# A change to a kernel

A Trainium2 kernel in Tile for eight cores. Each change is traced through the code before it is run; then its result is given, and at the end why.

## The inputs

From the reference program:

~~~python
kernel_name = 'mk_seq_preln_d1_jaxref_r4_0fe826'
_drawn_inputs = setup_float32
def setup_float32(seed: int=0):
    np.random.seed(seed)
    _w = jnp.asarray
    def _L0_attn_setup():
        import jax, jax.numpy as jnp
        import numpy as np
        N_HEADS = 16
        key = jax.random.key(0)
        ks = jax.random.split(key, 6)
        B, C, E = (2, 512, 256)
        s = 1.0 / np.sqrt(E)
        return {'x': jax.random.normal(ks[0], (B, C, E), jnp.float32), 'Wq': jax.random.normal(ks[1], (E, E), jnp.float32) * s, 'Wk': jax.random.normal(ks[2], (E, E), jnp.float32) * s, 'Wv': jax.random.normal(ks[3], (E, E), jnp.float32) * s, 'Wo': jax.random.normal(ks[4], (E, E), jnp.float32) * s, 'bo': jnp.zeros((E,), jnp.float32)}
    _L0_attn_in = _L0_attn_setup()
    def _L0_ffn_setup():
        import jax, jax.numpy as jnp
        import numpy as np
        BLOCK_SIZE = 32
        FP6_E2M3_MAX = 7.5
        def _build_fp6_e2m3_grid():
            vals = set()
            for bits in range(64):
                s = bits >> 5 & 1
                e = bits >> 3 & 3
                m = bits & 7
                v = m / 8.0 if e == 0 else (1.0 + m / 8.0) * 2.0 ** (e - 1)
                vals.add(-v if s else v)
            return np.array(sorted(vals), dtype=np.float32)
        _GRID = jnp.asarray(_build_fp6_e2m3_grid())
        def _nearest_on_grid(x, grid):
            idx = jnp.clip(jnp.searchsorted(grid, x), 0, grid.shape[0] - 1)
            idx_lo = jnp.maximum(idx - 1, 0)
            v_hi = grid[idx]
            v_lo = grid[idx_lo]
            return jnp.where(jnp.abs(x - v_lo) <= jnp.abs(x - v_hi), v_lo, v_hi)
        def _mx_quantize(t, eps=1e-30):
            rows, K = t.shape
            blocks = t.reshape(rows, K // BLOCK_SIZE, BLOCK_SIZE)
            scales = jnp.maximum(jnp.max(jnp.abs(blocks), axis=-1) / FP6_E2M3_MAX, eps)
            q = _nearest_on_grid(blocks / scales[..., None], _GRID)
            return (q, scales)
        key = jax.random.key(0)
        k1, k2, k3 = jax.random.split(key, 3)
        x = jax.random.normal(k1, (8, 2048, 256), dtype=jnp.float32)
        weight = jax.random.normal(k2, (256, 256), dtype=jnp.float32) * 0.02
        bias = jax.random.normal(k3, (256,), dtype=jnp.float32) * 0.02
        return {'x': x, 'weight': weight, 'bias': bias}
    _L0_ffn_in = _L0_ffn_setup()
    _d = {'L0_attn_x': _L0_attn_in['x'], 'L0_attn_Wq': _L0_attn_in['Wq'], 'L0_attn_Wk': _L0_attn_in['Wk'], 'L0_attn_Wv': _L0_attn_in['Wv'], 'L0_attn_Wo': _L0_attn_in['Wo'], 'L0_attn_bo': _L0_attn_in['bo'], 'L0_ffn_weight': _L0_ffn_in['weight'], 'L0_ffn_bias': _L0_ffn_in['bias']}
    _x0 = _d['L0_attn_x']
    _d['L0_attn_x'] = jax.random.normal(jax.random.fold_in(jax.random.key(0), 1), (4, 2048, 256), dtype=_x0.dtype)
    del _x0
    return _d
def setup_float32(seed=0):
    import zlib
    import numpy as np
    out = dict(_drawn_inputs(seed))
    spreads = {'L0_attn_bo': (0.0, 0.1)}
    factors = {'L0_ffn_bias': 2.938}
    for name, (base, spread) in spreads.items():
        noise = np.random.default_rng([zlib.crc32(name.encode()), seed]).standard_normal(out[name].shape)
        drawn = base * np.exp(spread * noise) if base else spread * noise
        out[name] = jnp.asarray(drawn.astype(out[name].dtype))
    for name, factor in factors.items():
        out[name] = (out[name] * factor).astype(out[name].dtype)
    return out
def setup_inputs():
    return {k: jnp.asarray(v).astype(jnp.bfloat16) for k, v in setup_float32(0).items()}
~~~

## The kernel

This version passes the check below.

~~~python
from concourse import mybir
import concourse.bass as bass
from concourse.kernels.custom_comms.mesh import tile_mesh_allgather_device
A = mybir.AluOpType
F = mybir.dt.float32
B = mybir.dt.bfloat16
I = mybir.dt.int32
AF = mybir.ActivationFunctionType
X = mybir.AxisListType.X
ET = mybir.EngineType
GROUPS = [list(range(8))]
NT = 16
EPS = 1e-5
VW = 18
CHUNKS = [[0, 1], [2, 3], [4, 5], [6], [7]]
LAG = 3
def input_shard_spec():
    return {"L0_attn_x": (("core_a", "core_b"), None, None)}
def kernel(tc, ins, outs):
    nc = tc.nc
    out = outs[0]
    x = ins["L0_attn_x"]
    wts = {n: ins["L0_attn_W" + n] for n in "qkvo"}
    wf, bo, bf = ins["L0_ffn_weight"], ins["L0_attn_bo"], ins["L0_ffn_bias"]
    with (
        tc.sbuf_pool(name="cst", bufs=1) as cp,
        tc.sbuf_pool(name="wk", bufs=2) as wp,
        tc.psum_pool(name="ps", bufs=1) as pp,
        tc.manual_schedule(engines={ET.PE, ET.Activation, ET.DVE}),
    ):
        xall = cp.tile([128, NT, 256], B, name="xall")
        xv = x[0].rearrange("(t r) e -> r t e", r=128)
        w = {n: cp.tile([128, 2, 256], B, name="w" + n) for n in "qkvo"}
        wfs = cp.tile([128, 2, 256], B, name="wfs")
        nc.sync.dma_start(out=xall[:, 0:2, :], in_=xv[:, 0:2, :])
        nc.scalar.dma_start(out=xall[:, 2:4, :], in_=xv[:, 2:4, :])
        nc.sync.dma_start(out=w["k"][:], in_=wts["k"].rearrange("(k p) n -> p k n", p=128))
        nc.scalar.dma_start(out=w["q"][:], in_=wts["q"].rearrange("(k p) n -> p k n", p=128))
        nc.sync.dma_start(out=xall[:, 4:8, :], in_=xv[:, 4:8, :])
        nc.scalar.dma_start(out=w["v"][:], in_=wts["v"].rearrange("(k p) n -> p k n", p=128))
        nc.sync.dma_start(out=w["o"][:], in_=wts["o"].rearrange("(k p) n -> p k n", p=128))
        nc.sync.dma_start(out=xall[:, 8:16, :], in_=xv[:, 8:16, :])
        nc.sync.dma_start(out=wfs[:], in_=wf.rearrange("(k p) n -> p k n", p=128))
        bo1 = cp.tile([1, 256], B, name="bo1")
        nc.sync.dma_start(out=bo1[:], in_=bo[:].rearrange("(o n) -> o n", o=1))
        bf1 = cp.tile([1, 256], B, name="bf1")
        nc.sync.dma_start(out=bf1[:], in_=bf[:].rearrange("(o n) -> o n", o=1))
        par = nc.sync.snap(nc.sync.partition_id() % 2)
        qoff = nc.tensor.snap(nc.tensor.partition_id() % 2 * 64)
        moff = nc.gpsimd.snap(nc.gpsimd.partition_id() % 2 * 64)
        xq = cp.tile([128, 8, 256], B, name="xq")
        xqv = x[0].rearrange("(u b h r) e -> b r h u e", b=2, h=2, r=64)
        for b in range(2):
            nc.sync.dma_start(out=xq[64 * b : 64 * b + 64, :, :], in_=xqv[b][:, bass.ds(par, 1), :, :])
        ident = cp.tile([128, 128], B, name="ident")
        nc.gpsimd.memset(ident[:], 0.0)
        nc.gpsimd.affine_select(out=ident[:], in_=ident[:], compare_op=A.not_equal, fill=1.0, base=0,
                                pattern=[[-1, 128]], channel_multiplier=1)
        pm = cp.tile([128, 2], F, name="pm")
        it = cp.tile([128, 1], I, name="it")
        nc.gpsimd.iota(it[:], pattern=[[0, 1]], base=0, channel_multiplier=1)
        nc.vector.tensor_scalar(it[:], it[:], 4, 1, op0=A.logical_shift_right, op1=A.bitwise_and)
        nc.vector.tensor_copy(pm[:, 1:2], it[:])
        nc.vector.tensor_scalar(pm[:, 0:1], pm[:, 1:2], -1.0, 1.0, op0=A.mult, op1=A.add)
        epsc = cp.tile([128, 1], F, name="epsc")
        nc.vector.memset(epsc[:], EPS)
        tri = cp.tile([128, 128], B, name="tri")
        nc.gpsimd.memset(tri[:], 1.0)
        nc.gpsimd.affine_select(out=tri[:], in_=tri[:], compare_op=A.is_ge, fill=0.0, base=0,
                                pattern=[[1, 128]], channel_multiplier=-1)
        mask = cp.tile([128, 64], B, name="mask")
        nc.gpsimd.tensor_copy(mask[:], tri[:, bass.ds(moff, 64)])
        ones = cp.tile([1, 128], B, name="ones")
        nc.gpsimd.memset(ones[:], 1.0)
        vaug = cp.tile([128, NT, 16, VW], B, name="vaug")
        nc.gpsimd.memset(vaug[:, 0:4, :, 16:18], 1.0)
        phs = []
        for i in range(6):
            ph = cp.tile([128, 2, 2, 2, 128], B, name=f"ph{i}")
            nc.gpsimd.memset(ph[:, :, :, :, 0:64], 0.0)
            phs.append(ph)
        nc.gpsimd.memset(vaug[:, 4:16, :, 16:18], 1.0)
        xnT = cp.tile([128, 2, NT * 128], B, name="xnT")
        kT = cp.tile([128, 2, NT * 128], B, name="kT")
        qT = cp.tile([128, 2, 2, 1024], B, name="qT")
        xT4 = xnT[:].rearrange("p e (t r) -> p e t r", r=128)
        def stats(g):
            st = wp.tile([128, 4, 6], F, name="st")
            mv = wp.tile([128, 4, 2], F, name="mv", bufs=3)
            for i in range(4):
                nc.vector.bn_stats(st[:, i], xall[:, 4 * g + i])
            for i in range(4):
                nc.vector.bn_aggr(mv[:, i], st[:, i])
            return mv
        def normed(g, mv, rs):
            xn = wp.tile([128, 4, 256], B, name="xn")
            for i in range(4):
                nc.vector.tensor_scalar(xn[:, i], xall[:, 4 * g + i], mv[:, i, 0:1], rs[:, i : i + 1],
                                        op0=A.subtract, op1=A.mult)
            return xn
        def transposed(g, xn):
            tp = pp.tile([128, 2, 512], B, name="tp", tag="m", bufs=1)
            for i in range(4):
                for e in range(2):
                    nc.tensor.transpose(tp[:, e, 128 * i : 128 * i + 128],
                                        xn[:, i, 128 * e : 128 * e + 128], ident[:])
            return tp
        def k_mm(g, m, ps):
            cs = slice(512 * g, 512 * g + 512)
            for e in range(2):
                nc.tensor.matmul(ps, lhsT=w["k"][:, e, 128 * m : 128 * m + 128], rhs=xnT[:, e, cs],
                                 start=e == 0, stop=e == 1)
        def q_mm(g, m, ps):
            for e in range(2):
                nc.tensor.matmul(ps, lhsT=w["q"][:, e, 128 * m : 128 * m + 128],
                                 rhs=xT4[:, e, 4 * g : 4 * g + 4, bass.ds(qoff, 64)], start=e == 0, stop=e == 1)
        def q_evac(g, hp, ms, ps):
            nc.vector.tensor_scalar(qT[:, hp, ms, 256 * g : 256 * g + 256], ps, pm[:, hp : hp + 1], None, op0=A.mult)
        def v_mm(g, t2, ps):
            for i in range(2):
                t = 4 * g + 2 * t2 + i
                for e in range(2):
                    nc.tensor.matmul(ps[:, i], lhsT=xnT[:, e, 128 * t : 128 * t + 128], rhs=w["v"][:, e],
                                     start=e == 0, stop=e == 1)
        def v_evac(g, t2, ps):
            t = 4 * g + 2 * t2
            nc.vector.tensor_copy(vaug[:, t : t + 2, :, 0:16], ps.rearrange("p t (h d) -> p t h d", d=16))
        def first_stage():
            cs = slice(0, 512)
            mv = stats(0)
            rs = wp.tile([128, 4], F, name="rs")
            nc.scalar.activation(rs[:], mv[:, :, 1], AF.Sqrt, bias=epsc[:])
            nc.vector.reciprocal(rs[:], rs[:])
            dummy = wp.tile([128, 1], F, name="dummy")
            nc.scalar.activation(dummy[:], epsc[:], AF.Exp)
            xn = normed(0, mv, rs)
            tp = transposed(0, xn)
            nc.vector.tensor_copy(xnT[:, 0, cs], tp[:, 0])
            nc.scalar.copy(xnT[:, 1, cs], tp[:, 1])
            psk = pp.tile([128, 2, 512], F, name="psk0", tag="s", bufs=3)
            psq = pp.tile([128, 2, 512], F, name="psq0", tag="s", bufs=3)
            k_mm(0, 0, psk[:, 0])
            q_mm(0, 0, psq[:, 0, 0:256])
            nc.scalar.copy(kT[:, 0, cs], psk[:, 0])
            k_mm(0, 1, psk[:, 1])
            q_mm(0, 1, psq[:, 1, 0:256])
            nc.scalar.copy(kT[:, 1, cs], psk[:, 1])
            mv1 = stats(1)
            q_evac(0, 0, 0, psq[:, 0, 0:256])
            vh, t = newton_start(mv1[:, :, 1], 4)
            rs1 = wp.tile([128, 4], F, name="rs")
            newton_end(rs1[:], vh, t, 4)
            q_evac(0, 1, 0, psq[:, 0, 0:256])
            q_evac(0, 0, 1, psq[:, 1, 0:256])
            q_evac(0, 1, 1, psq[:, 1, 0:256])
            return mv1, rs1
        def newton_start(var, n):
            vh = wp.tile([128, n], F, name=f"rs_v{n}")
            nc.vector.tensor_scalar(vh[:], var, 1.0, EPS, op0=A.mult, op1=A.add)
            t = wp.tile([128, n], I, name=f"rs_t{n}")
            nc.vector.tensor_single_scalar(t[:], vh[:].bitcast(I), 1, op=A.logical_shift_right)
            nc.vector.tensor_scalar(t[:], t[:], -1.0, 1597463007.0, op0=A.mult, op1=A.add)
            return vh, t
        def newton_end(y, vh, t, n):
            cur = t[:].bitcast(F)
            for i in range(2):
                a = wp.tile([128, n], F, name=f"rs_a{n}")
                nc.gpsimd.tensor_tensor(a[:], cur, cur, op=A.mult)
                nc.gpsimd.tensor_tensor(a[:], a[:], vh[:], op=A.mult)
                nc.gpsimd.tensor_scalar(a[:], a[:], -0.5, 1.5, op0=A.mult, op1=A.add)
                nc.gpsimd.tensor_tensor(y, cur, a[:], op=A.mult)
                cur = y
        def values(g):
            for t2 in range(2):
                ps = pp.tile([128, 2, 256], F, name="psv", tag="m", bufs=1)
                v_mm(g, t2, ps[:])
                yield 0, True, True
                v_evac(g, t2, ps[:])
        def stage_in(g, mv=None, rs=None):
            if mv is None:
                st = wp.tile([128, 4, 6], F, name="st")
                mv = wp.tile([128, 4, 2], F, name="mv", bufs=3)
                for i in range(4):
                    nc.vector.bn_stats(st[:, i], xall[:, 4 * g + i])
                    if i == 1:
                        yield 0, False, False
                for i in range(4):
                    nc.vector.bn_aggr(mv[:, i], st[:, i])
                rs = wp.tile([128, 4], F, name="rs")
                vh, t = newton_start(mv[:, :, 1], 4)
                newton_end(rs[:], vh, t, 4)
                yield 2500, False, False
            xn = normed(g, mv, rs)
            yield 0, True, False
            tp = transposed(g, xn)
            yield 0, True, True
            nc.vector.tensor_copy(xnT[:, :, 512 * g : 512 * g + 512], tp[:])
            for m in range(2):
                ps = pp.tile([128, 512], F, name="psk", tag="m", bufs=1)
                k_mm(g, m, ps[:])
                yield 0, True, True
                nc.vector.tensor_copy(kT[:, m, 512 * g : 512 * g + 512], ps[:])
            psq = pp.tile([128, 2, 256], F, name="psq", tag="m", bufs=1)
            for m in range(2):
                q_mm(g, m, psq[:, m])
            yield 0, True, True
            for hp in range(2):
                q_evac(g, hp, slice(0, 2), psq[:])
            scored.add(g)
            yield from values(g)
        scored = {0}
        def scales(v, rs75, tag):
            bm = wp.tile([128, 8], F, name=tag + "bm")
            nc.vector.tensor_reduce(bm[:], v.rearrange("p (b k) -> p b k", k=32), axis=X, op=A.max,
                                    apply_absolute_value=True)
            return bm
        def quantize(eng, v, bm, rs, rs75, xd, tag):
            sc = wp.tile([128, 8], F, name=tag + "sc")
            nc.vector.tensor_scalar(sc[:], bm[:], rs75, 1e-30, op0=A.mult, op1=A.max)
            ri = wp.tile([128, 8], F, name=tag + "ri")
            nc.vector.reciprocal(ri[:], sc[:])
            if rs is not None:
                nc.vector.tensor_scalar(ri[:], ri[:], rs, None, op0=A.mult)
            t = wp.tile([128, 256], F, name=tag + "t")
            nc.vector.tensor_tensor(t[:].rearrange("p (b k) -> p b k", k=32), v.rearrange("p (b k) -> p b k", k=32),
                                    ri[:].unsqueeze(2).broadcast_to([128, 8, 32]), op=A.mult)
            c = wp.tile([128, 256], F, name=tag + "c")
            nc.vector.tensor_single_scalar(c[:].bitcast(I), t[:].bitcast(I), 0x7F800000, op=A.bitwise_and)
            nc.vector.tensor_scalar(c[:], c[:], 1.0, 1.5 * 2.0**20, op0=A.max, op1=A.mult)
            u = wp.tile([128, 256], F, name=tag + "u")
            eng.tensor_tensor(u[:], t[:], c[:], op=A.add)
            eng.tensor_tensor(u[:], u[:], c[:], op=A.subtract)
            eng.tensor_tensor(xd.rearrange("p (b k) -> p b k", k=32), u[:].rearrange("p (b k) -> p b k", k=32),
                              sc[:].unsqueeze(2).broadcast_to([128, 8, 32]), op=A.mult)
        wdT = cp.tile([128, 2, 256], B, name="wdT")
        xres = cp.tile([128, 8, 256], F, name="xres")
        bfb = cp.tile([128, 256], F, name="bfb")
        def stage_w():
            ps = pp.tile([128, 2, 256], F, name="psb", tag="m", bufs=1)
            nc.tensor.matmul(ps[:, 0], lhsT=ones[:], rhs=bo1[:], start=True, stop=True)
            nc.tensor.matmul(ps[:, 1], lhsT=ones[:], rhs=bf1[:], start=True, stop=True)
            yield 0, True, True
            bob = cp.tile([128, 256], F, name="bob")
            nc.vector.tensor_copy(bob[:], ps[:, 0])
            nc.vector.tensor_copy(bfb[:], ps[:, 1])
            wvs = []
            for m in range(2):
                wv = wp.tile([128, 256], F, name="wv")
                nc.gpsimd.tensor_copy(wv[:], wfs[:, m])
                wvs.append(wv)
            nc.gpsimd.tensor_tensor(xres[:], xq[:], bob[:].unsqueeze(1).broadcast_to([128, 8, 256]), op=A.add)
            wds = []
            yield 1500, False, False
            for m in range(2):
                wd = wp.tile([128, 256], B, name="wd")
                quantize(nc.gpsimd, wvs[m][:], scales(wvs[m][:], None, "qw"), None, 1.0 / 7.5, wd[:], "qw")
                wds.append(wd)
                yield 2000, m == 1, False
            yield 4000, True, False
            for m in range(2):
                tp = pp.tile([128, 2, 128], B, name="tpw", tag="m", bufs=1)
                for e in range(2):
                    nc.tensor.transpose(tp[:, e], wds[m][:, 128 * e : 128 * e + 128], ident[:])
                yield 0, True, True
                nc.vector.tensor_copy(wdT[:, :, 128 * m : 128 * m + 128], tp[:])
        every = cp.tile([128, 8, 8, 256], B, name="every")
        ov = out.rearrange("n (u b h r) e -> u b r n h e", u=8, b=2, h=2, r=64)
        ctxs = [cp.tile([128, 256], B, name=f"ctxs{i}") for i in range(8)]
        def ctx_T(u, e, cT):
            tp = pp.tile([128, 128], B, name="tpc1", tag="m", bufs=1)
            nc.tensor.transpose(tp[:], ctxs[u][:, 128 * e : 128 * e + 128], ident[:])
            nc.vector.tensor_copy(cT[:, e], tp[:])
        def wo_mm(cT):
            ps = pp.tile([128, 256], F, name="pso", tag="m", bufs=1)
            for e in range(2):
                nc.tensor.matmul(ps[:], lhsT=cT[:, e], rhs=w["o"][:, e], start=e == 0, stop=e == 1)
            return ps
        def post_in(u, ps):
            x1 = wp.tile([128, 256], F, name="x1")
            nc.vector.tensor_tensor(x1[:], ps[:], xres[:, u], op=A.add)
            st = wp.tile([128, 6], F, name="st2")
            mv = wp.tile([128, 2], F, name="mv2")
            nc.vector.bn_stats(st[:], x1[:])
            nc.vector.bn_aggr(mv[:], st[:])
            return x1, mv
        def biased(x1):
            x1b = wp.tile([128, 256], F, name="x1b", bufs=3)
            nc.gpsimd.tensor_tensor(x1b[:], x1[:], bfb[:], op=A.add)
            return x1b
        def centred(x1, mv):
            xc = wp.tile([128, 256], F, name="xc")
            nc.vector.tensor_scalar(xc[:], x1[:], mv[:, 0:1], None, op0=A.subtract)
            return xc, scales(xc[:], None, "qx")
        def post_out(u, xd, x1b, tail):
            tp = pp.tile([128, 2, 128], B, name="tpx", tag="m", bufs=1)
            for e in range(2):
                nc.tensor.transpose(tp[:, e], xd[:, 128 * e : 128 * e + 128], ident[:])
            yield 0, True, True
            xT = wp.tile([128, 2, 128], B, name="xT")
            nc.vector.tensor_copy(xT[:], tp[:])
            ps = pp.tile([128, 256], F, name="psf", tag="m", bufs=1)
            for e in range(2):
                nc.tensor.matmul(ps[:], lhsT=xT[:, e], rhs=wdT[:, e], start=e == 0, stop=e == 1)
            yield 0, True, True
            mine = wp.tile([128, 256], B, name="mine")
            nc.vector.tensor_tensor(mine[:], ps[:], x1b[:], op=A.add)
            tile_mesh_allgather_device(tc, every[:, u], mine[:], "R p f -> S p R f", replica_groups=GROUPS)
            for b in range(2):
                for h in range(2):
                    eng = nc.sync if (b == 0 or not tail) else nc.scalar
                    eng.dma_start(out=ov[u, b][:, :, h, :],
                                  in_=every[64 * b : 64 * b + 64, u].rearrange("r (n h) e -> r n h e", h=2)[:, :, h, :])
        def post(u):
            cT = wp.tile([128, 2, 128], B, name="cT")
            tp = pp.tile([128, 2, 128], B, name="tpc", tag="m", bufs=1)
            for e in range(2):
                nc.tensor.transpose(tp[:, e], ctxs[u][:, 128 * e : 128 * e + 128], ident[:])
            yield 0, True, True
            nc.vector.tensor_copy(cT[:], tp[:])
            ps = wo_mm(cT)
            yield 0, True, True
            x1, mv = post_in(u, ps)
            rs = wp.tile([128, 2], F, name="rs2")
            vh, t = newton_start(mv[:, 1:2], 1)
            newton_end(rs[:, 0:1], vh, t, 1)
            nc.gpsimd.tensor_scalar(rs[:, 1:2], rs[:, 0:1], 1.0 / 7.5, 0.0, op0=A.mult, op1=A.add)
            x1b = biased(x1)
            xc, bm = centred(x1, mv)
            yield 2500, False, False
            xd = wp.tile([128, 256], B, name="xd")
            quantize(nc.gpsimd, xc[:], bm, rs[:, 0:1], rs[:, 1:2], xd[:], "qx")
            yield 4500, True, False
            yield from post_out(u, xd, x1b, False)
        cT_tail = cp.tile([128, 2, 128], B, name="cT_tail")
        def tail_a(u):
            ctx_T(u, 0, cT_tail)
            yield 0, True, False
        def tail_b(u):
            ctx_T(u, 1, cT_tail)
            x1, mv = post_in(u, wo_mm(cT_tail))
            x1b = biased(x1)
            rs = wp.tile([128, 2], F, name="rs2")
            nc.scalar.activation(rs[:, 0:1], mv[:, 1:2], AF.Sqrt, bias=epsc[:])
            xc, bm = centred(x1, mv)
            nc.vector.reciprocal(rs[:, 0:1], rs[:, 0:1])
            nc.vector.tensor_scalar(rs[:, 1:2], rs[:, 0:1], 1.0 / 7.5, None, op0=A.mult)
            xd = wp.tile([128, 256], B, name="xd")
            quantize(nc.vector, xc[:], bm, rs[:, 0:1], rs[:, 1:2], xd[:], "qx")
            yield from post_out(u, xd, x1b, True)
        rounds = []
        for c, qts in enumerate(CHUNKS):
            nq = len(qts)
            for m in range(2):
                hc = 128 * nq
                pieces = [("half", hc)]
                for hp in range(2):
                    full = []
                    for t in range(2 * qts[-1] + 1):
                        f = min(q for q in qts if 2 * q >= t)
                        full.append(("full", 128 * (qts[-1] + 1 - f), hp, t, f))
                    pieces += sorted(full, key=lambda s: -s[1] if nq > 1 else -s[3])
                if c == 0:
                    pieces = pieces[1:] + pieces[:1]
                cur = []
                n0 = len(rounds)
                for p in pieces + [None]:
                    if p is None or sum(q[1] for q in cur) + p[1] > 512:
                        rounds.append(dict(c=c, m=m, qts=qts, pieces=cur, cols=sum(q[1] for q in cur)))
                        cur = []
                    cur.append(p)
                rounds[n0]["first"] = True
                rounds[-1]["last"] = True
        phc = [0]
        def emit_S(rd):
            m, qts = rd["m"], rd["qts"]
            rd["S"] = [pp.tile([128, 2, 512], F, name="S", tag="s", bufs=3) for _ in range(2)]
            mm, col = [], 0
            for p in rd["pieces"]:
                if p[0] == "half":
                    for hp in range(2):
                        for q in qts:
                            mm.append((hp, 2 * q + 1, col, 128 * q + 64, 64))
                            col += 64
                else:
                    _, n, hp, t, f = p
                    mm.append((hp, t, col, 128 * f, n))
                    col += n
            for hp, t, col, q0, n in mm:
                for s in range(4):
                    nc.tensor.matmul(
                        rd["S"][s // 2][:, s % 2, col : col + n],
                        lhsT=kT[32 * s : 32 * s + 32, m, 128 * t : 128 * t + 128],
                        rhs=qT[32 * s : 32 * s + 32, hp, m, q0 : q0 + n],
                        start=True, stop=True, skip_group_check=True)
        def runs(rd):
            out, col = [], 0
            for p in rd["pieces"]:
                if p[0] == "half" or not out or out[-1][0] == "half":
                    out.append([p[0], col, 0])
                out[-1][2] += p[1]
                col += p[1]
            return out
        def emit_exp(rd):
            nq = len(rd["qts"])
            rd["P"], rd["H"] = [], []
            for pr in range(2):
                S = rd["S"][pr]
                rd["P"].append(wp.tile([128, 2, 512], B, name="P", bufs=10))
                for kind, c0, n in runs(rd):
                    if kind == "half":
                        rd["H"].append(phs[phc[0] % len(phs)])
                        phc[0] += 1
                        nc.scalar.activation(
                            rd["H"][pr][:, :, :, 0:nq, 64:128],
                            S[:, :, c0 : c0 + n].rearrange("p s (h q k) -> p s h q k", h=2, q=nq),
                            AF.Exp, scale=1.0 / 16.0)
                    else:
                        nc.scalar.activation(rd["P"][pr][:, :, c0 : c0 + n], S[:, :, c0 : c0 + n],
                                             AF.Exp, scale=1.0 / 16.0)
        def emit_masks(rd):
            eng = nc.vector if rd["c"] else nc.gpsimd
            nq = len(rd["qts"])
            for pr in range(2):
                col = 0
                for p in rd["pieces"]:
                    if p[0] == "half":
                        for s in range(2):
                            pv = rd["H"][pr][:, s, :, 0:nq, 64:128]
                            eng.tensor_tensor(
                                pv, pv, mask[:].unsqueeze(1).unsqueeze(1).broadcast_to([128, 2, nq, 64]), op=A.mult)
                    elif p[3] == 2 * p[4]:
                        pv = rd["P"][pr][:, :, col : col + 64]
                        eng.tensor_tensor(pv, pv, mask[:].unsqueeze(1).broadcast_to([128, 2, 64]), op=A.mult)
                    col += p[1]
        ctx_of = {}
        def emit_PV(rd):
            c, m, qts = rd["c"], rd["m"], rd["qts"]
            nq = len(qts)
            first, last = rd.get("first", False), rd.get("last", False)
            if first:
                ctx_of[0] = pp.tile([128, nq, 8, 17], F, name="ctx", tag="ctx", bufs=1)
            ctx = ctx_of[0]
            todo = []
            for s in range(4):
                col = 0
                for p in rd["pieces"]:
                    if p[0] == "half":
                        for hp in range(2):
                            for i, q in enumerate(qts):
                                todo.append((i, 2 * s + hp, 2 * q + 1, rd["H"][s // 2][:, s % 2, hp, i, :]))
                    else:
                        for k in range(p[1] // 128):
                            lhsT = rd["P"][s // 2][:, s % 2, col + 128 * k : col + 128 * k + 128]
                            todo.append((p[4] - qts[0] + k, 2 * s + p[2], p[3], lhsT))
                    col += p[1]
            for i, hh, t, lhsT in todo:
                nc.tensor.matmul(ctx[:, i, hh, :], lhsT=lhsT, rhs=vaug[:, t, 8 * m + hh, 0:17],
                                 start=first, stop=last, skip_group_check=True)
                first = False
            if last:
                ri = wp.tile([128, nq, 8], F, name="ri")
                nc.vector.reciprocal(ri[:], ctx[:, :, :, 16])
                for i, q in enumerate(qts):
                    nc.vector.tensor_tensor(
                        ctxs[q][:, 128 * m : 128 * m + 128].rearrange("p (h d) -> p h d", d=16), ctx[:, i, :, 0:16],
                        ri[:, i].unsqueeze(2).broadcast_to([128, 8, 16]), op=A.mult)
                if c == len(CHUNKS) - 1:
                    bg.append(Bg((tail_b if m else tail_a)(qts[0])))
                elif m == 1:
                    for q in qts:
                        bg.append(Bg(post(q)))
        class Bg:
            def __init__(self, gen):
                self.gen, self.ready, self.bank = gen, 0, True
        bg = []
        clock = [0.0]
        holder = [None]
        def step(item):
            try:
                delay, item.bank, hold = next(item.gen)
                item.ready = clock[0] + delay
                holder[0] = item if hold else (None if holder[0] is item else holder[0])
                return True
            except StopIteration:
                if holder[0] is item:
                    holder[0] = None
                bg.remove(item)
                return False
        def run_bg(steps):
            for _ in range(steps):
                for item in list(bg):
                    if item.ready <= clock[0] and (holder[0] in (None, item) or not item.bank):
                        step(item)
                        break
                else:
                    return
        mv1, rs1 = first_stage()
        stages = {0: Bg(values(0)), 1: Bg(stage_in(1, mv1, rs1)), 2: Bg(stage_in(2)), 3: Bg(stage_in(3))}
        for g in (1, 2, 3):
            stages[g].bank = False
        bg += [stages[1], stages[0]]
        at_start = {1: [stages[2], Bg(stage_w())], 2: [stages[3]]}
        def finish_holder(but):
            while holder[0] not in (None, but):
                step(holder[0])
        def pv(rd):
            item = stages.get(rd["c"])
            if item in bg:
                finish_holder(item)
                while step(item):
                    pass
            emit_PV(rd)
        for r, rd in enumerate(rounds):
            bg[0:0] = at_start.pop(rd["c"], [])
            item = stages.get(rd["c"])
            if item and rd["c"] not in scored:
                finish_holder(item)
                while rd["c"] not in scored:
                    step(item)
            emit_S(rd)
            emit_exp(rd)
            if r >= 2:
                emit_masks(rounds[r - 2])
            if r >= LAG:
                pv(rounds[r - LAG])
            clock[0] += 2 * (2 * rd["cols"] * 0.833 + 60)
            run_bg(1 if rd["c"] and any(i in bg for i in stages.values()) else 2)
        while len(bg):
            clock[0] += 1e6
            run_bg(1)
        for rd in rounds[-2:]:
            emit_masks(rd)
        for rd in rounds[-LAG:]:
            emit_PV(rd)
        while bg:
            clock[0] += 1e6
            run_bg(1)
~~~

## The check

Each version is built for the chip and then run in the instruction-level simulator with its race detector on. The run must end, and the outputs must be finite and agree with the reference within bounds. A version can fail by a data race, a semaphore race, a deadlock, NaN or inf, wrong values, a read of memory that it has not written, or a refusal by the build. The simulator fills memory that was never written with NaN and refuses most reads of bytes that still belong to an earlier tile. Tile gives a tile its slot at its first write; tiles of one tag take their slots in the order in which the code first writes them, while other ready work may be reordered; a deadlock over slots is found when the kernel is built.

## Change 1, to the kernel above

~~~diff
--- before.py
+++ after.py
@@ -250,6 +250,7 @@
                 wvs.append(wv)
             nc.gpsimd.tensor_tensor(xres[:], xq[:], bob[:].unsqueeze(1).broadcast_to([128, 8, 256]), op=A.add)
             wds = []
+            scored.add("res")
             yield 1500, False, False
             for m in range(2):
                 wd = wp.tile([128, 256], B, name="wd")
@@ -263,6 +264,7 @@
                     nc.tensor.transpose(tp[:, e], wds[m][:, 128 * e : 128 * e + 128], ident[:])
                 yield 0, True, True
                 nc.vector.tensor_copy(wdT[:, :, 128 * m : 128 * m + 128], tp[:])
+            scored.add("wd")
         every = cp.tile([128, 8, 8, 256], B, name="every")
         ov = out.rearrange("n (u b h r) e -> u b r n h e", u=8, b=2, h=2, r=64)
         ctxs = [cp.tile([128, 256], B, name=f"ctxs{i}") for i in range(8)]
@@ -311,6 +313,8 @@
                     eng.dma_start(out=ov[u, b][:, :, h, :],
                                   in_=every[64 * b : 64 * b + 64, u].rearrange("r (n h) e -> r n h e", h=2)[:, :, h, :])
         def post(u):
+            while "res" not in scored:
+                yield 1000, True, False
             cT = wp.tile([128, 2, 128], B, name="cT")
             tp = pp.tile([128, 2, 128], B, name="tpc", tag="m", bufs=1)
             for e in range(2):
@@ -330,6 +334,8 @@
             xd = wp.tile([128, 256], B, name="xd")
             quantize(nc.gpsimd, xc[:], bm, rs[:, 0:1], rs[:, 1:2], xd[:], "qx")
             yield 4500, True, False
+            while "wd" not in scored:
+                yield 1000, True, False
             yield from post_out(u, xd, x1b, False)
         cT_tail = cp.tile([128, 2, 128], B, name="cT_tail")
         def tail_a(u):
@@ -486,10 +492,13 @@
                     holder[0] = None
                 bg.remove(item)
                 return False
-        def run_bg(steps):
+        def run_bg(steps, again):
+            done = []
             for _ in range(steps):
                 for item in list(bg):
-                    if item.ready <= clock[0] and (holder[0] in (None, item) or not item.bank):
+                    if (item.ready <= clock[0] and (holder[0] in (None, item) or not item.bank)
+                            and (again or item not in done)):
+                        done.append(item)
                         step(item)
                         break
                 else:
@@ -524,14 +533,14 @@
             if r >= LAG:
                 pv(rounds[r - LAG])
             clock[0] += 2 * (2 * rd["cols"] * 0.833 + 60)
-            run_bg(1 if rd["c"] and any(i in bg for i in stages.values()) else 2)
+            run_bg(2, rd["c"] == 0)
         while len(bg):
             clock[0] += 1e6
-            run_bg(1)
+            run_bg(1, True)
         for rd in rounds[-2:]:
             emit_masks(rd)
         for rd in rounds[-LAG:]:
             emit_PV(rd)
         while bg:
             clock[0] += 1e6
-            run_bg(1)
+            run_bg(1, True)
~~~

### Trace

1. Hunks in order.
   - `stage_w` adds `"res"` to `scored` after the `xres` write.
   - `stage_w` adds `"wd"` after the last `wdT` copy.
   - `post` spins on `"res"` before `cT` and tag `m`.
   - `post` spins on `"wd"` before `post_out`.
   - `run_bg` gains `again`; with it False, an item steps once per call.
   - The round loop always asks for two steps, with repeats only in chunk 0. The drain loops pass True.
   - No shape, tag, index or semaphore changes. What moves is the code order of background work on PE, DVE and GPSIMD, and so the turns on tag `m` (`bufs=1`) and the two-slot `wk` tags.

2. Names. `scored = {0}` is a kernel-level set, bound before any generator body runs, so both closures find it. The strings do not disturb `rd["c"] not in scored`, which tests integers. Both calls of `run_bg` outside the round loop now carry the second argument, and `finish_holder` and `pv` call `step` directly.

3. Round counts.
   - Chunk 0 has pieces 256,128,128 | 256,128,128 | 256, which is 3 rounds per m: r0-r5.
   - Chunk 1 totals 3328 columns, 7 per m: r6-r19.
   - Chunk 2 totals 5376, 11 per m: r20-r41.
   - Chunk 3 has 27 pieces of 128, 7 per m: r42-r55.
   - Chunk 4 has 31, 8 per m: r56-r71.
   - A full round adds 1826 to `clock`, a 256-column round 973.
   - With `LAG = 3`, posts 0 and 1 arrive at r8, 2 and 3 at r22, 4 and 5 at r44, 6 at r58, and `tail_a` at r66.

4. First trips, r0-r5. The call is `run_bg(2, True)`, the old behaviour. Stage 1 takes two steps in each of r0, r1 and r2, ending with `scored.add(1)` and its first `v_mm` held. At r3 `pv` finishes that holder, then `values(0)`. `bg` is empty by r3's `run_bg`.

5. r6-r10, where the order first differs. `bg` is [S2, W].
   - r6: S2 half of its stats; W writes `psb`, holder W.
   - r7: S2 ends its stats without `m` (bank False); W reads `psb`, writes `xres`, adds `"res"`, frees the holder.
   - r8: S2 is short of 2500; W quantizes `wd` 0; P0 finds `"res"`, transposes into `tpc`, holds.
   - r9: S2 runs `normed`, no PSUM; P0 copies `cT` and fills `pso`.
   - r10: S2 wants the bank and is blocked; W quantizes `wd` 1; P0 runs `post_in` and frees the holder.

   Can two `m` tiles be open at once? Every `m` tile left open at a yield is under a `True, True` yield. Steps taken with bank False are only `bn_stats` with `bn_aggr` and `newton_start`/`newton_end`, `normed`, and `quantize` with its `scales`, none of which writes tag `m`. The test `holder[0] in (None, item) or not item.bank` closes it.

6. Middle trips.
   - r11: S2 transposes and holds. It moves one step per round through r17, when it ends.
   - r12: P0, bank False, quantizes `xd` (2799 elapsed against 2500).
   - r15: `scored.add(2)`, well before r20 needs it.
   - r17: W takes its empty 4000 yield.
   - r18: P0 spins on `"wd"` with no hold; P1 opens `tpc`.
   - r19: P1 fills `pso`.
   - r20: S3 is inserted in front and steps; W is ready but blocked; P1 runs `post_in`.
   - r21: W opens `tpw` 0.
   - r22: W goes on; P1 quantizes its `xd`.
   - r23: S3 runs `normed`; W makes the last copy and adds `"wd"`.
   - r24-r30: S3 holds, adding 3 at r28, long before r42.
   - r30: P0 enters `post_out`; it ends at r32, where P1 enters.

7. Could a delayed post run its tags out of slots, with a write on an in-order engine waiting for a read coded later? P0 and P1 together hold two `xd` of two slots and two `x1b` of three. The third writer would be P2. It arrives at r22, but its first step needs the bank: r22 is W's, r23 spends both steps on S3 and W, r24-r30 are S3's, r30-r34 are P0's then P1's. P2 opens `tpc` at r34, after P1's `mine` in the same round. So `xd`, `xc`, `cT`, `x1` and `rs2` never need a third slot before the first's last read has been coded. Likewise `wd` and `wv` have two tiles in two slots, and `qw` tags are apart from `qx`.

8. Does a spin starve the generator that sets its flag? In the drain loop a post ahead of W would spin without end, since 1e6 exceeds 1000. But W is put in by `bg[0:0]` at r6 and posts come by `bg.append`, so W stands ahead; it ends at r23 in any case. A spinning post yields hold False, so it does not keep the bank from W.

9. Do the moved reads still follow their writes in code order? `xres` and `bfb` are written at r7 and first read at r10 by `post_in` and `biased`. `wdT` is complete at r23 and read first at r31. `vaug` for chunk 2 is filled by r17, ahead of its first PV at r23; for chunk 3 by r30, ahead of r45. Tile derives the waits from this order, GPSIMD's `xres` to DVE included.

10. Last trips. P2 starts at r34 and P3 at r36; their quantized outputs come at r38 and r40, and they end at r43 and r45. P4 follows P3. Posts 4 and 5 have until r58, and P6 until the end. At most two posts are ever between `xd` and `post_out`, because posts arrive in pairs and the older pair has left. `tail_a` opens and copies its `tpc1` inside one step under the bank test; `tail_b` runs after the loop, with `wdT` long done. The allgathers keep the order u = 0..7, the same on every core.

11. Engine and arithmetic legality: no instruction is added or altered, so PSUM access, dtypes and accumulation flags stay as they were. The rotation of `phs`, `P` and `S` depends on rounds, not on background steps.

12. Weighing. No fault is met. The riskiest new access is P1's quantized `xd` at r22 while P0's still waits for `"wd"`: it fills both slots. Bank holding through S3's yields keeps P2 out until r34, which closes it. The forecast is that the version builds, ends, and agrees with the reference.

Verdict before the run: it passes the check (chance of passing: 91 in 100).

### Result

The version passed the check.

## Why change 1 passed

A near version read memory that it had not written, or went out of bounds:

~~~text
concourse.bass_interp.WorkerFailure: Worker process crashed during simulation: 1 (exit code 1), 2 (exit code 1), 3 (exit code 1), 4 (exit code 1), 5 (exit code 1), 6 (exit code 1), 7 (exit code 1), 8 (exit code 1)
Worker 1 raised RuntimeError: Attempt to read data for sbuf tensor wdT_171 (id: 32) accessed memory that's uninitialized
(The other workers' errors are in this exception's `raised`, and on stderr.)
~~~

From that version to this one:

~~~diff
--- before.py
+++ after.py
@@ -251,4 +251,5 @@
             nc.gpsimd.tensor_tensor(xres[:], xq[:], bob[:].unsqueeze(1).broadcast_to([128, 8, 256]), op=A.add)
             wds = []
+            scored.add("res")
             yield 1500, False, False
             for m in range(2):
@@ -264,4 +265,5 @@
                 yield 0, True, True
                 nc.vector.tensor_copy(wdT[:, :, 128 * m : 128 * m + 128], tp[:])
+            scored.add("wd")
         every = cp.tile([128, 8, 8, 256], B, name="every")
         ov = out.rearrange("n (u b h r) e -> u b r n h e", u=8, b=2, h=2, r=64)
@@ -312,4 +314,6 @@
                                   in_=every[64 * b : 64 * b + 64, u].rearrange("r (n h) e -> r n h e", h=2)[:, :, h, :])
         def post(u):
+            while "res" not in scored:
+                yield 1000, True, False
             cT = wp.tile([128, 2, 128], B, name="cT")
             tp = pp.tile([128, 2, 128], B, name="tpc", tag="m", bufs=1)
@@ -331,4 +335,6 @@
             quantize(nc.gpsimd, xc[:], bm, rs[:, 0:1], rs[:, 1:2], xd[:], "qx")
             yield 4500, True, False
+            while "wd" not in scored:
+                yield 1000, True, False
             yield from post_out(u, xd, x1b, False)
         cT_tail = cp.tile([128, 2, 128], B, name="cT_tail")
~~~

The weakest place is the read of `wdT` in `post_out`: `rhs=wdT[:, e]`. The emission order of the generators decides whether its writer, `stage_w`, has already been coded. Tile orders a read only behind writes coded before it.

The new `run_bg(2, rd["c"] == 0)` lets a post advance in the same round as a stage. Recounted, post 0 quantizes at r12. At r17 `stage_w` only takes its empty `yield 4000, True, False`. At r18 it is still waiting, the bank is free and post 0 is ready. Without the flags post 0 would open `tpx` there and emit the `wdT` matmul at r19, before any copy into `wdT`. That matches the near version's "sbuf tensor wdT_171 ... uninitialized".

Here `while "wd" not in scored:` makes post 0 yield at r18. `scored.add("wd")` follows the last copy, at r23, and the first matmul comes at r31. The spin yields hold False, and `stage_w` stands ahead in `bg`, so it cannot be starved.

The `"res"` flag is set at r7, before post 0 arrives at r8, so it does not bind on this schedule.

In the unchanged kernel the one-step rounds held post 0's quantize back to r31. `stage_w` began its 4000 delay in that round, ahead of post 0's 4500. The rule comes from the code and the message.

The trace in hindsight. The forecast was right. Steps 6 and 9 decide it: post 0 spins at r18, `"wd"` is set at r23, and `wdT` is first read at r31. The recount of rounds, clock additions and arrivals agrees.

Step 10 is false in "posts arrive in pairs": `CHUNKS` holds `[6]`, so post 6 comes alone at r58. Its conclusion stands: posts 4 and 5 have ended by r56, so post 6 opens no third `xd`.

Step 12 named the second `xd` slot as the riskiest access. The near version's message points to `wdT`, which step 9 had closed. Step 12 is also wrong that S3's holding alone keeps post 2 out until r34: S3 ends at r30, and posts 0 and 1 hold the bank from there, as step 7 says.

The pass settles, at the build, the slot and starvation doubts of steps 7 and 8. It settles nothing about the chip.

To carry over. When a change lets background generators interleave differently, trace each shared buffer's first coded read against its last coded write, round by round. Check that any flag which replaces list order is set after that write and cannot starve its setter.
